# Expert-routed feed-forward, causal grouped attention, then the same feed-forward again

A Trainium2 kernel in raw Bass, and a series of changes to it. Each change is traced through the code, then its result is given.

The kernel normalises 2048 tokens, picks two of eight experts per token, sorts the pairs into 39 slots blocks of 128 rows, and adds each block's expert output into a DRAM tensor by indirect accumulating DMA. Causal attention follows: `project` builds the query, key and value stacks, and `attend` runs four query blocks of 512 rows, with `score` and `weigh` per unit and the output projection and next routing of the previous block popped from `extra`. The same routing and expert code then runs again on `out`. All addresses and PSUM banks are fixed by hand. Order between queues comes only from counting semaphores: `Queue.mark` adds 1 per marked engine instruction, `Landing.mark` adds 16 per DMA, and `Queue.need` waits for a count unless that queue has already waited for as much.

## The inputs

The reference program's inputs, by name, type and shape:

~~~text
L0_attn_x: float32 [1, 2048, 512]
L0_attn_wq: float32 [512, 512]
L0_attn_wk: float32 [512, 128]
L0_attn_wv: float32 [512, 128]
L0_attn_wo: float32 [512, 512]
L0_ffn_router_w: float32 [8, 512]
L0_ffn_w1: float32 [8, 512, 256]
L0_ffn_w2: float32 [8, 512, 256]
L0_ffn_w3: float32 [8, 256, 512]
~~~

## The kernel

This version passes the check below.

~~~python
from contextlib import ExitStack
import concourse.bass as bass
from concourse import mybir
P = 128
T = 2048
D = 512
NT = T // P
NE = 8
FF = 256
NJ = 39
NS = NJ * P
RW = 516
QH = 16
HD = 32
KVH = 4
NB = 4
BQ = 512
F32 = mybir.dt.float32
F32R = mybir.dt.float32r
BF16 = mybir.dt.bfloat16
I32 = mybir.dt.int32
U32 = mybir.dt.uint32
ALU = mybir.AluOpType
ACT = mybir.ActivationFunctionType
AX = mybir.AxisListType
C_ID = 0
C_PAD = 128
C_IOTA = 130
C_TRI8 = C_IOTA + P
C_THR = C_TRI8 + 64
C_IOTAJ = C_THR + 16
C_TOK = C_IOTAJ + NJ * NE
CW = C_TOK + 2 * NT
CB_U = 0
CB_ONE = 128
CB_MASK = 256
CBW = 768
KB1 = 1024
BASE = 16640
Q0 = BASE
Q1 = Q0 + 32 * KB1
Q3 = Q0 + 96 * KB1
A_K = Q0 + 128 * KB1
A_V = A_K + 32 * KB1
A_T = A_V + 8 * KB1
KEEP = 225600
NG = 5
class Queue:
    def __init__(self, nc, ctx, eng, name):
        self.e = eng
        self.s = ctx.enter_context(nc.semaphore(f"s_{name}"))
        self.n = 0
        self.seen = {}
    def need(self, *marks):
        for m in marks:
            if m is not None and self.seen.get(m[0].name, 0) < m[1]:
                self.e.wait_ge(m[0], m[1])
                self.seen[m[0].name] = m[1]
    def mark(self, ins):
        self.n += 1
        ins.then_inc(self.s, 1)
        return (self.s, self.n)
class Landing:
    def __init__(self, nc, ctx, name):
        self.s = ctx.enter_context(nc.semaphore(f"d_{name}"))
        self.n = 0
    def mark(self, ins):
        self.n += 16
        ins.then_inc(self.s, 16)
        return (self.s, self.n)
class Prog:
    pass
def setup(nc, ctx):
    g = Prog()
    g.nc = nc
    g.ctx = ctx
    g.pe = Queue(nc, ctx, nc.tensor, "pe")
    g.act = Queue(nc, ctx, nc.scalar, "act")
    g.dve = Queue(nc, ctx, nc.vector, "dve")
    g.pool = Queue(nc, ctx, nc.gpsimd, "pool")
    g.sp = Queue(nc, ctx, nc.sync, "sp")
    g.bank = [ctx.enter_context(nc.psum_tensor(f"bank{i}", [P, 2, 512], F32)) for i in range(4)]
    g.land = {}
    return g
def land(g, name):
    if name not in g.land:
        g.land[name] = Landing(g.nc, g.ctx, name)
    return g.land[name]
def bk(g, i):
    return g.bank[i // 2][:, i % 2, :]
class Area:
    def __init__(self, g, at, end):
        self.g, self.at, self.end = g, at, end
    def __call__(self, name, shape, dt=F32):
        n = 2 if dt == BF16 else 4
        for d in shape[1:]:
            n *= d
        t = self.g.nc.alloc_sbuf_tensor_at(name, shape, dt, offset=self.at)
        self.at += -(-n // 32) * 32
        assert self.at <= self.end, (name, self.at, self.end)
        return t
class Banks:
    def __init__(self, ids):
        self.ids, self.free, self.n = ids, [None] * len(ids), 0
    def take(self):
        self.n = (self.n + 1) % len(self.ids)
        return self.n, self.ids[self.n], self.free[self.n]
def rstd_of(g, var_eps, sd, y, t, ready):
    dve, act, nc = g.dve, g.act, g.nc
    act.need(ready)
    m = act.mark(nc.scalar.activation(sd, var_eps, ACT.Sqrt))
    dve.need(m)
    m = dve.mark(nc.vector.reciprocal(y, sd))
    dve.need(m)
    m = dve.mark(nc.vector.tensor_tensor(t, y, y, ALU.mult))
    dve.need(m)
    m = dve.mark(nc.vector.tensor_tensor(t, t, var_eps, ALU.mult))
    dve.need(m)
    m = dve.mark(nc.vector.tensor_scalar(t, t, -0.5, 1.5, ALU.mult, ALU.add))
    dve.need(m)
    return dve.mark(nc.vector.tensor_tensor(y, y, t, ALU.mult))
class Router:
    def __init__(self, g, f, area, small, xnd, RT):
        self.g, self.f, self.xnd, self.RT = g, f, xnd, RT
        self.XN = area(f"XN{f}", [P, 4, D])
        self.xT = area(f"xT{f}", [P, 2, D])
        self.st = small(f"st{f}", [P, 4, 6])
        self.mv = small(f"mv{f}", [P, 4, 2])
        self.sm = small(f"sm{f}", [P, 4, 4])
        self.LG = small(f"LG{f}", [P, NT, NE])
        self.M8 = small(f"M8{f}", [P, NT, 8])
        self.I8 = small(f"I8{f}", [P, NT, 8], U32)
        self.m_xn = None
        self.m_store = None
        self.m_tr = [None] * NT
        self.m_xT = [None] * NT
        self.m_lg = [None] * NT
        self.m_lc = [None] * NT
        self.m_ix = [None] * NT
    def norm(self, q, x4, ready):
        g, nc, dve = self.g, self.g.nc, self.g.dve
        st, mv, sm = self.st, self.mv, self.sm
        dve.need(*ready)
        for c in range(4):
            m = dve.mark(nc.vector.bn_stats(st[:, c, :], x4[:, c, :]))
        dve.need(m)
        for c in range(4):
            m = dve.mark(nc.vector.bn_aggr(mv[:, c, :], st[:, c, :]))
        dve.need(m)
        m = dve.mark(nc.vector.tensor_scalar(sm[:, 0, :], mv[:, :, 1], 1e-5, None, ALU.add))
        m = rstd_of(g, sm[:, 0, :], sm[:, 1, :], sm[:, 2, :], sm[:, 3, :], m)
        dve.need(m, self.m_store, self.m_tr[4 * q - 1] if q else None)
        for c in range(4):
            self.m_xn = dve.mark(nc.vector.tensor_scalar(self.XN[:, c, :], x4[:, c, :], mv[:, c, 0:1],
                                                         sm[:, 2, c:c + 1], ALU.subtract, ALU.mult))
        g.sp.need(self.m_xn)
        self.m_store = land(g, f"xn{self.f}").mark(nc.sync.dma_start(
            self.xnd[512 * q:512 * q + 512, :].rearrange("(i p) d -> p i d", p=P), self.XN[:]))
    def turn(self, i, banks):
        g, nc, pe, act = self.g, self.g.nc, self.g.pe, self.g.act
        n, w, free = banks.take()
        pe.need(self.m_xn, free, g.m_const)
        for k in range(4):
            ins = nc.tensor.transpose(bk(g, w)[:, k * P:k * P + P], self.XN[:, i % 4, k * P:k * P + P],
                                      g.K[:, C_ID:C_ID + P])
        self.m_tr[i] = pe.mark(ins)
        act.need(self.m_tr[i], self.m_lg[i - 2] if i >= 2 else None)
        self.m_xT[i] = banks.free[n] = act.mark(nc.scalar.copy(self.xT[:, i % 2, :], bk(g, w)))
    def logits(self, i, banks):
        g, nc, pe, dve = self.g, self.g.nc, self.g.pe, self.g.dve
        n, w, free = banks.take()
        pe.need(self.m_xT[i], free, g.m_rt)
        for k in range(4):
            ins = nc.tensor.matmul(bk(g, w)[:, 0:NE], self.xT[:, i % 2, k * P:k * P + P],
                                   self.RT[:, k * NE:k * NE + NE], start=(k == 0), stop=(k == 3))
        self.m_lg[i] = pe.mark(ins)
        dve.need(self.m_lg[i])
        self.m_lc[i] = banks.free[n] = dve.mark(nc.vector.tensor_copy(self.LG[:, i, :], bk(g, w)[:, 0:NE]))
    def best(self, q):
        g, nc, dve = self.g, self.g.nc, self.g.dve
        dve.need(self.m_lc[4 * q + 3])
        for i in range(4 * q, 4 * q + 4):
            m = dve.mark(nc.vector.max(self.M8[:, i, :], self.LG[:, i, :]))
        dve.need(m)
        for i in range(4 * q, 4 * q + 4):
            self.m_ix[i] = dve.mark(nc.vector.max_index(self.I8[:, i, :], self.M8[:, i, :], self.LG[:, i, :]))
def route(g, f, R, after):
    nc, pe, act, dve, sp = g.nc, g.pe, g.act, g.dve, g.sp
    big = Area(g, A_K, A_T)
    LL = big(f"LL{f}", [P, 2 * NT, P])
    HV = big(f"HV{f}", [P, 2 * NT, 3, NJ])
    K = big(f"KF{f}", [P, CW])
    small = g.small
    IF = small(f"IF{f}", [P, 2, NT])
    OH = small(f"OH{f}", [P, 2, NT, NE])
    A = small(f"A{f}", [P, NT, NE], BF16)
    cm = small(f"cm{f}", [P, NE, 16])
    tl = small(f"tl{f}", [P, NE])
    c8 = small(f"c8{f}", [P, NE, NE])
    ba = small(f"ba{f}", [P, NE])
    en = small(f"en{f}", [P, NE])
    SL = small(f"SL{f}", [P, NT, NE])
    SF = small(f"SF{f}", [P, 2 * NT])
    SI = small(f"SI{f}", [P, 2 * NT], I32)
    HI = small(f"HI{f}", [P, 2, 2 * NT], I32)
    HF = small(f"HF{f}", [P, 2, 2 * NT])
    cj = small(f"cj{f}", [P, NJ, NE])
    EF = small(f"EF{f}", [P, NJ])
    EI = small(f"EI{f}", [P, NJ], I32)
    wd = small(f"wd{f}", [P, 4, NT])
    WV = small(f"WV{f}", [P, 2, NT])
    TF = small(f"TF{f}", [P, NJ])
    TD = small(f"TD{f}", [P, NJ])
    TK = small(f"TK{f}", [P, NJ], U32)
    DI = small(f"DI{f}", [P, NJ], U32)
    DW = small(f"DW{f}", [P, NJ])
    M8, I8 = R.M8, R.I8
    sp.need(*after)
    m_k = land(g, f"k{f}").mark(nc.sync.dma_start(K[:], g.consts))
    dve.need(R.m_ix[NT - 1], *after)
    m_d = dve.mark(nc.vector.tensor_tensor(wd[:, 0, :], M8[:, :, 1], M8[:, :, 0], ALU.subtract))
    act.need(m_d)
    m_e = act.mark(nc.scalar.activation(wd[:, 1, :], wd[:, 0, :], ACT.Exp))
    m = dve.mark(nc.vector.tensor_copy(IF[:], I8[:, :, 0:2].rearrange("p i k -> p k i")))
    dve.need(m, m_k)
    m = dve.mark(nc.vector.tensor_tensor(
        OH[:], K[:, C_IOTA:C_IOTA + NE].unsqueeze(1).unsqueeze(1).to_broadcast([P, 2, NT, NE]),
        IF[:].unsqueeze(3).to_broadcast([P, 2, NT, NE]), ALU.is_equal))
    dve.need(m)
    m_A = dve.mark(nc.vector.tensor_tensor(A[:], OH[:, 0, :, :], OH[:, 1, :, :], ALU.add))
    pe.need(m_A, *after)
    one = g.KB[:, CB_ONE:CB_ONE + P]
    for i in range(NT):
        ins = nc.tensor.matmul(bk(g, 1)[:, 0:NE], one, A[:, i, :], start=(i == 0), stop=(i == NT - 1))
    m_n = pe.mark(ins)
    nc.tensor.matmul(bk(g, 0)[:, 0:P], g.KB[:, CB_U:CB_U + P], A[:].rearrange("p i e -> p (i e)"),
                     start=True, stop=False)
    for i in range(NT - 1):
        n = NT - 1 - i
        ins = nc.tensor.matmul(bk(g, 0)[:, (i + 1) * NE:P].rearrange("p (i e) -> p i e", e=NE), one,
                               A[:, i:i + 1, :].to_broadcast([P, n, NE]), start=False, stop=(i == NT - 2))
    m_rk = pe.mark(ins)
    dve.need(m_n)
    m = dve.mark(nc.vector.tensor_tensor(
        cm[:], bk(g, 1)[:, 0:NE].unsqueeze(2).to_broadcast([P, NE, 16]),
        K[:, C_THR:C_THR + 16].unsqueeze(1).to_broadcast([P, NE, 16]), ALU.is_gt))
    dve.need(m)
    m = dve.mark(nc.vector.tensor_reduce(tl[:], cm[:], AX.X, ALU.add))
    dve.need(m)
    m = dve.mark(nc.vector.tensor_tensor(
        c8[:], K[:, C_TRI8:C_TRI8 + 64].rearrange("p (a b) -> p a b", b=NE),
        tl[:].unsqueeze(1).to_broadcast([P, NE, NE]), ALU.mult))
    dve.need(m)
    m_ba = dve.mark(nc.vector.tensor_reduce(ba[:], c8[:], AX.X, ALU.add))
    dve.need(m_ba, m_rk)
    m = dve.mark(nc.vector.scalar_tensor_tensor(
        out=SL[:], in0=ba[:].unsqueeze(1).to_broadcast([P, NT, NE]), scalar=128.0,
        in1=bk(g, 0)[:, 0:P].rearrange("p (i e) -> p i e", e=NE), op0=ALU.mult, op1=ALU.add))
    dve.need(m)
    for k in range(2):
        m = dve.mark(nc.vector.tensor_tensor(OH[:, k], SL[:], OH[:, k], ALU.mult))
    dve.need(m)
    m = dve.mark(nc.vector.tensor_reduce(SF[:].rearrange("p (k i) -> p k i", k=2), OH[:], AX.X, ALU.add))
    dve.need(m)
    m = dve.mark(nc.vector.tensor_copy(SI[:], SF[:]))
    dve.need(m)
    nc.vector.tensor_scalar(HI[:, 0, :], SI[:], 7, None, ALU.logical_shift_right)
    m = dve.mark(nc.vector.tensor_scalar(HI[:, 1, :], SI[:], 127, None, ALU.bitwise_and))
    dve.need(m)
    m_hf = dve.mark(nc.vector.tensor_copy(HF[:], HI[:]))
    dve.need(m_e)
    m = dve.mark(nc.vector.tensor_scalar(wd[:, 2, :], wd[:, 1, :], 1.0, None, ALU.add))
    dve.need(m)
    m = dve.mark(nc.vector.reciprocal(wd[:, 3, :], wd[:, 2, :]))
    dve.need(m)
    m = dve.mark(nc.vector.tensor_tensor(wd[:, 0, :], wd[:, 1, :], wd[:, 3, :], ALU.mult))
    nc.vector.tensor_scalar(WV[:, 0, :], wd[:, 3, :], 0.5, None, ALU.mult)
    dve.need(m)
    m_w = dve.mark(nc.vector.tensor_scalar(WV[:, 1, :], wd[:, 0, :], 0.5, None, ALU.mult))
    dve.need(m_hf, m_w)
    iot = K[:, C_IOTA:C_IOTA + P]
    m = dve.mark(nc.vector.tensor_tensor(
        HV[:, :, 2, :], iot[:, 0:NJ].unsqueeze(1).to_broadcast([P, 2 * NT, NJ]),
        HF[:, 0, :].unsqueeze(2).to_broadcast([P, 2 * NT, NJ]), ALU.is_equal))
    dve.need(m)
    nc.vector.tensor_tensor(HV[:, :, 0, :], HV[:, :, 2, :],
                            K[:, C_TOK:C_TOK + 2 * NT].unsqueeze(2).to_broadcast([P, 2 * NT, NJ]), ALU.mult)
    m_hv = dve.mark(nc.vector.tensor_tensor(
        HV[:, :, 1, :], HV[:, :, 2, :],
        WV[:].rearrange("p k i -> p (k i)").unsqueeze(2).to_broadcast([P, 2 * NT, NJ]), ALU.mult))
    for q in range(4):
        m_ll = dve.mark(nc.vector.tensor_tensor(
            LL[:, 8 * q:8 * q + 8, :], iot.unsqueeze(1).to_broadcast([P, 8, P]),
            HF[:, 1, 8 * q:8 * q + 8].unsqueeze(2).to_broadcast([P, 8, P]), ALU.is_equal))
        pe.need(m_hv, m_ll)
        for n in range(8 * q, 8 * q + 8):
            ins = nc.tensor.matmul(bk(g, 2)[:, 0:3 * NJ], LL[:, n, :], HV[:, n, :, :].rearrange("p v j -> p (v j)"),
                                   start=(n == 0), stop=(n == 2 * NT - 1))
    m_sl = pe.mark(ins)
    m_en = dve.mark(nc.vector.tensor_tensor(en[:], ba[:], tl[:], ALU.add))
    dve.need(m_en)
    m = dve.mark(nc.vector.tensor_tensor(
        cj[:], K[:, C_IOTAJ:C_IOTAJ + NJ * NE].rearrange("p (j e) -> p j e", e=NE),
        en[:].unsqueeze(1).to_broadcast([P, NJ, NE]), ALU.is_ge))
    dve.need(m)
    m = dve.mark(nc.vector.tensor_reduce(EF[:], cj[:], AX.X, ALU.add))
    dve.need(m)
    m = dve.mark(nc.vector.tensor_scalar(EF[:], EF[:], float(NE - 1), None, ALU.min))
    dve.need(m)
    m_EI = dve.mark(nc.vector.tensor_copy(EI[:], EF[:]))
    dve.need(m_sl)
    ps = bk(g, 2)
    nc.vector.tensor_copy(TF[:], ps[:, 0:NJ])
    nc.vector.tensor_copy(DW[:], ps[:, NJ:2 * NJ])
    m = dve.mark(nc.vector.tensor_scalar(TD[:], ps[:, 2 * NJ:3 * NJ], K[:, C_PAD + 1:C_PAD + 2], K[:, C_PAD:C_PAD + 1],
                                         ALU.mult, ALU.add))
    dve.need(m)
    m_TK = dve.mark(nc.vector.tensor_copy(TK[:], TF[:]))
    m_DI = dve.mark(nc.vector.tensor_tensor(DI[:], TD[:], TF[:], ALU.add))
    return TK, DI, DW, EI, m_TK, m_DI, m_EI
def experts(g, f, acc, acc_ready, xnd, W12, W3, w_ready, routed, m_store):
    nc, pe, act, dve, pool = g.nc, g.pe, g.act, g.dve, g.pool
    TK, DI, DW, EI, m_TK, m_DI, m_EI = routed
    ident = g.K[:, C_ID:C_ID + P]
    t = Area(g, A_T, A_T + 30 * KB1)
    XG = t(f"XG{f}", [P, NG, D])
    XGT = t(f"XGT{f}", [P, 2, D])
    G1 = t(f"G1{f}", [P, 2, FF])
    GG = t(f"GG{f}", [P, 2, FF])
    GT = t(f"GT{f}", [P, 2, FF])
    Y = t(f"Y{f}", [P, 3, D])
    m_xg = [None] * NJ
    m_T = [None] * NJ
    m_xgt = [None] * NJ
    m_H = [None] * NJ
    m_gg = [None] * NJ
    m_gt = [None] * NJ
    m_G = [None] * NJ
    m_Yp = [None] * NJ
    m_Y = [None] * NJ
    m_add = [None] * NJ
    ev = [None] * NJ
    at = lambda ms, j: ms[j] if 0 <= j < len(ms) else None
    def gather(j):
        pool.need(m_TK, m_DI, m_store, at(m_T, j - NG))
        m_xg[j] = land(g, f"xg{j % NG}").mark(nc.gpsimd.indirect_dma_start(
            out=XG[:, j % NG, :], out_offset=None, in_=xnd[:, :],
            in_offset=bass.IndirectOffsetOnAxis(ap=TK[:, j:j + 1], axis=0)))
    def transp(j):
        pe.need(m_xg[j], at(m_xgt, j - 1), m_DI)
        for k in range(4):
            ins = nc.tensor.transpose(bk(g, 0)[:, k * P:k * P + P], XG[:, j % NG, k * P:k * P + P], ident)
        m_T[j] = pe.mark(ins)
        act.need(m_T[j], at(m_H, j - 2))
        m_xgt[j] = act.mark(nc.scalar.copy(XGT[:, j % 2, :], bk(g, 0)))
    def up(j):
        pe.need(m_EI, w_ready)
        ev[j] = nc.tensor.value_load(EI[0:1, j:j + 1], min_val=0, max_val=NE - 1)
        pe.need(m_xgt[j], at(m_gg, j - 2))
        for k in range(4):
            ins = nc.tensor.matmul(bk(g, 2 + j % 2), XGT[:, j % 2, k * P:k * P + P],
                                   W12[:, bass.ds(ev[j] * 2048 + k * 512, 512)], start=(k == 0), stop=(k == 3))
        m_H[j] = pe.mark(ins)
        act.need(m_H[j], at(m_gg, j - 2))
        m = act.mark(nc.scalar.activation(G1[:, j % 2, :], bk(g, 2 + j % 2)[:, 0:FF], ACT.Silu))
        dve.need(m, at(m_G, j - 2))
        m_gg[j] = dve.mark(nc.vector.tensor_tensor(GG[:, j % 2, :], G1[:, j % 2, :],
                                                   bk(g, 2 + j % 2)[:, FF:2 * FF], ALU.mult))
    def gtr(j):
        pe.need(m_gg[j], at(m_gt, j - 1))
        for k in range(2):
            ins = nc.tensor.transpose(bk(g, 1)[:, k * P:k * P + P], GG[:, j % 2, k * P:k * P + P], ident)
        m_G[j] = pe.mark(ins)
        dve.need(m_G[j], at(m_Yp, j - 2))
        m_gt[j] = dve.mark(nc.vector.tensor_copy(GT[:, j % 2, :], bk(g, 1)[:, 0:FF]))
    def down(j):
        pe.need(m_gt[j], at(m_Y, j - 2))
        for k in range(2):
            ins = nc.tensor.matmul(bk(g, 4 + j % 2), GT[:, j % 2, k * P:k * P + P],
                                   W3[:, bass.ds(ev[j] * 1024 + k * 512, 512)], start=(k == 0), stop=(k == 1))
        m_Yp[j] = pe.mark(ins)
        dve.need(m_Yp[j], at(m_add, j - 3))
        m_Y[j] = dve.mark(nc.vector.tensor_scalar(Y[:, j % 3, :], bk(g, 4 + j % 2), DW[:, j:j + 1], None, ALU.mult))
        pool.need(m_Y[j], at(m_add, j - 1), *acc_ready)
        m_add[j] = land(g, f"add{f}").mark(nc.gpsimd.indirect_dma_start(
            out=acc[:, :], out_offset=bass.IndirectOffsetOnAxis(ap=DI[:, j:j + 1], axis=0),
            in_=Y[:, j % 3, :], in_offset=None, compute_op=ALU.add))
    for j in range(NG - 1):
        gather(j)
    transp(0)
    for j in range(NJ + 1):
        if j < NJ:
            up(j)
        if j >= 1:
            gtr(j - 1)
        if j + 1 < NJ:
            transp(j + 1)
        if j + NG - 1 < NJ:
            gather(j + NG - 1)
        if j >= 1:
            down(j - 1)
    return m_add[NJ - 1]
def project(g, x1, x1_done, wq, wk, wv, rope, state):
    nc, pe, act, dve, sp = g.nc, g.pe, g.act, g.dve, g.sp
    ident = g.K[:, C_ID:C_ID + P]
    Qs, Ks, V = state
    t = Area(g, A_T, KEEP)
    WQ = t("WQ", [P, 4, 768])
    X = t("XA", [P, 3, D])
    cs = t("cs", [P, 3, 64])
    xT = t("xTA", [P, 2, D])
    t1 = t("t1", [P, 640])
    t2 = t("t2", [P, 640])
    N = t("NA", [P, 20, 96], F32R)
    st = t("stA", [P, 6])
    mv = t("mvA", [P, 3, 2])
    sm = t("smA", [P, 4])
    Nf = N[:].bitcast(F32)
    for q in (sp, dve, act, pe):
        q.need(*x1_done)
    m_w = None
    for ap, o, n in ((wq, 0, 512), (wk, 512, 128), (wv, 640, 128)):
        m_w = land(g, "wqkv").mark(nc.sync.dma_start(WQ[:, :, o:o + n], ap.rearrange("(k p) n -> p k n", p=P)))
    m_x = [None] * NT
    m_cs = [None] * NT
    m_xT = [None] * NT
    m_tr = [None] * NT
    m_P = [None] * NT
    m_rope = [None] * NT
    m_v = [None] * NT
    m_N = [None] * NT
    m_T = [None] * NT
    m_ev = {}
    m_xn = [None] * NT
    at = lambda ms, j: ms[j] if 0 <= j < len(ms) else None
    hd = lambda ap: ap.rearrange("p (h d) -> p h d", d=HD)
    m_one = dve.mark(nc.vector.memset(Ks[96:98, :, :].bitcast(F32), 1.0))
    def load(i):
        b = i % 3
        sp.need(at(m_tr, i - 3), at(m_rope, i - 3))
        m_x[i] = land(g, f"xa{b}").mark(nc.sync.dma_start(X[:, b, :], x1[i * P:i * P + P, :]))
        m_cs[i] = land(g, f"cs{b}").mark(nc.sync.dma_start(cs[:, b, :], rope[i * P:i * P + P, :]))
    def norm(i):
        b = i % 3
        dve.need(m_x[i])
        m = dve.mark(nc.vector.bn_stats(st[:], X[:, b, :]))
        dve.need(m)
        m = dve.mark(nc.vector.bn_aggr(mv[:, b, :], st[:]))
        dve.need(m)
        m = dve.mark(nc.vector.tensor_scalar(sm[:, 0:1], mv[:, b, 1:2], 1e-5, None, ALU.add))
        m = rstd_of(g, sm[:, 0:1], sm[:, 1:2], sm[:, 2:3], sm[:, 3:4], m)
        dve.need(m)
        m_xn[i] = dve.mark(nc.vector.tensor_scalar(X[:, b, :], X[:, b, :], mv[:, b, 0:1], sm[:, 2:3],
                                                   ALU.subtract, ALU.mult))
    def transp(i):
        pe.need(m_xn[i], at(m_xT, i - 1))
        for k in range(4):
            ins = nc.tensor.transpose(bk(g, 4)[:, k * P:k * P + P], X[:, i % 3, k * P:k * P + P], ident)
        m_tr[i] = pe.mark(ins)
        act.need(m_tr[i], at(m_P, i - 2))
        m_xT[i] = act.mark(nc.scalar.copy(xT[:, i % 2, :], bk(g, 4)))
    def qkv(i):
        pe.need(m_w, m_xT[i], at(m_rope, i - 2), at(m_v, i - 2))
        for o, n in ((0, 512), (512, 256)):
            for k in range(4):
                ins = nc.tensor.matmul(g.bank[i % 2][:, o // 512, 0:n], xT[:, i % 2, k * P:k * P + P],
                                       WQ[:, k, o:o + n], start=(k == 0), stop=(k == 3))
        m_P[i] = pe.mark(ins)
    def rope_split(i):
        b = i % 3
        flat = g.bank[i % 2][:].rearrange("p a n -> p (a n)")
        qk = hd(flat[:, 0:640])
        turn = lambda lo: cs[:, b, lo:lo + 16].unsqueeze(1).to_broadcast([P, 20, 16])
        dve.need(m_P[i], m_cs[i], at(m_N, i - 1))
        nc.vector.tensor_tensor(hd(t1[:]), qk, cs[:, b, 0:32].unsqueeze(1).to_broadcast([P, 20, HD]), ALU.mult)
        nc.vector.tensor_tensor(hd(t2[:])[:, :, 0:16], qk[:, :, 16:32], turn(32), ALU.mult)
        m_rope[i] = dve.mark(nc.vector.tensor_tensor(hd(t2[:])[:, :, 16:32], qk[:, :, 0:16], turn(48), ALU.mult))
        act.need(m_rope[i])
        m_v[i] = act.mark(nc.scalar.copy(V[:, i, :], flat[:, 640:768]))
        dve.need(m_rope[i])
        m_r = dve.mark(nc.vector.tensor_tensor(t1[:], t1[:], t2[:], ALU.add))
        r = hd(t1[:])
        act.need(m_r, at(m_T, i - 1))
        nc.scalar.copy(N[:, 0:16, 0:64].rearrange("p h (a d) -> p h a d", a=2),
                       r[:, 0:16, :].unsqueeze(2).to_broadcast([P, 16, 2, HD]))
        m_hi = act.mark(nc.scalar.copy(N[:, 16:20, :].rearrange("p h (a d) -> p h a d", d=HD)[:, :, 0:3:2, :],
                                       r[:, 16:20, :].unsqueeze(2).to_broadcast([P, 4, 2, HD])))
        if i + 2 < NT:
            norm(i + 2)
        dve.need(m_r, m_hi, at(m_T, i - 1))
        nc.vector.tensor_tensor(N[:, 0:16, 64:96], r[:, 0:16, :], Nf[:, 0:16, 0:32], ALU.subtract)
        m_N[i] = dve.mark(nc.vector.tensor_tensor(N[:, 16:20, 32:64], r[:, 16:20, :], Nf[:, 16:20, 0:32],
                                                  ALU.subtract))
    ring = Banks([5, 6, 7])
    def stack(i):
        pe.need(m_N[i])
        for q in range(5):
            n, w, free = ring.take()
            pe.need(free)
            for h in range(4):
                ins = nc.tensor.transpose(bk(g, w)[0:96, h * P:h * P + P], Nf[:, 4 * q + h, :], ident)
            m_T[i] = pe.mark(ins)
            src = bk(g, w)[0:96, :].rearrange("p (h n) -> p h n", h=4)
            if q < 4:
                dst = Qs[i // 4][0:96, 4 * q:4 * q + 4, (i % 4) * P:(i % 4) * P + P]
            else:
                dst = Ks[0:96, :, i * P:i * P + P]
            if q != 2:
                act.need(m_T[i])
                ring.free[n] = m_ev[(i, q)] = act.mark(nc.scalar.copy(dst, src))
            else:
                dve.need(m_T[i])
                ring.free[n] = m_ev[(i, q)] = dve.mark(nc.vector.tensor_copy(dst, src))
    load(0)
    load(1)
    load(2)
    norm(0)
    norm(1)
    transp(0)
    for i in range(NT + 1):
        if i < NT:
            qkv(i)
        if i >= 1:
            stack(i - 1)
        if i + 1 < NT:
            transp(i + 1)
        if i < NT:
            rope_split(i)
        if i + 3 < NT:
            load(i + 3)
    return [m_one, m_v[NT - 1]] + [m_ev[(NT - 1, q)] for q in range(5)]
def attend(g, state, ready, x1, wo, out, make_router):
    nc, pe, act, dve, pool, sp = g.nc, g.pe, g.act, g.dve, g.pool, g.sp
    ident = g.K[:, C_ID:C_ID + P]
    mask = g.KB[:, CB_MASK:CB_MASK + 512]
    Qs, Ks, V = state
    t = Area(g, A_T, KEEP)
    WO = t("WO", [P, 4, D])
    PP = [t(f"PP{i}", [P, 2, BQ]) for i in range(3)]
    OT = t("OT", [P, 4, BQ])
    RC = t("RC", [P, BQ])
    mT = t("mT", [32, BQ], F32R)
    ones = t("ones", [P, HD])
    PM = t("PM", [P, 64, 4])
    M2 = t("M2", [P, 4, QH, 2], F32R)
    NM = t("NM", [P, 64])
    M2f = M2[:].bitcast(F32)
    low = Area(g, Q0, Q1)
    XO = low("XO", [P, 4, D])
    R = make_router(low)
    scale = float(HD) ** -0.5
    for q in (sp, dve, act, pe, pool):
        q.need(*ready)
    m_wo = land(g, "wo").mark(nc.sync.dma_start(WO[:], wo.rearrange("(k p) n -> p k n", p=P)))
    m_ones = dve.mark(nc.vector.memset(ones[:], 1.0))
    spare = Banks([6, 7])
    m_m = [None] * NB
    m_mt = [None]
    def top(b, h, c, k):
        i, w, free = spare.take()
        n = BQ if k < b else (c + 1) * P
        pe.need(free)
        m = pe.mark(nc.tensor.matmul(bk(g, w)[:, 0:n], Qs[b][0:96, h, c * P:c * P + P],
                                     Ks[0:96, h // 4, k * BQ:k * BQ + n], start=True, stop=True))
        dve.need(m, m_mt[0])
        dst = PM[:, h * 4 + c, k:k + 1]
        if k < b:
            spare.free[i] = dve.mark(nc.vector.tensor_reduce(dst, bk(g, w)[:, 0:n], AX.X, ALU.max))
        else:
            spare.free[i] = dve.mark(nc.vector.tensor_tensor_reduce(
                out=bk(g, w)[:, 0:n], in0=bk(g, w)[:, 0:n], in1=mask[:, BQ - n:BQ], scale=1.0,
                scalar=-3.0e38, op0=ALU.add, op1=ALU.max, accum_out=dst))
    def turn(b):
        dve.need(*spare.free)
        m = dve.mark(nc.vector.tensor_reduce(NM[:], PM[:, :, 0:b + 1], AX.X, ALU.max, negate=True))
        dve.need(m, m_mt[0])
        nm = NM[:].rearrange("p (h c) -> p c h", c=4)
        m = dve.mark(nc.vector.tensor_copy(M2[:, :, :, 0], nm))
        dve.need(m)
        m = dve.mark(nc.vector.tensor_tensor(M2[:, :, :, 1], nm, M2f[:, :, :, 0], ALU.subtract))
        i, w, free = spare.take()
        pe.need(m, free)
        for c in range(4):
            ins = nc.tensor.transpose(bk(g, w)[0:32, c * P:c * P + P],
                                      M2f[:, c, :, :].rearrange("p h a -> p (h a)"), ident)
        m_mt[0] = pe.mark(ins)
        dve.need(m_mt[0], m_m[b - 1] if b else None)
        spare.free[i] = dve.mark(nc.vector.tensor_copy(mT[:], bk(g, w)[0:32, :]))
        sp.need(spare.free[i])
        for h in range(QH):
            m_m[b] = land(g, f"m{b}").mark(nc.sync.dma_start(
                Qs[b][96:98, h, :].bitcast(F32), mT[2 * h:2 * h + 2, :].bitcast(F32)))
    units = [(b, p, k) for b in range(NB) for p in range(8) for k in range(4 * b + 4)]
    uid = {u: n for n, u in enumerate(units)}
    m_S = {}
    m_E = {}
    m_P = {}
    m_free = {}
    m_norm = {}
    m_proj = [None] * NB
    m_add = [None] * NB
    m_x2 = [None] * NB
    def first(b, k):
        return max(0, k - 4 * b) * P
    def score(u):
        b, p, k = u
        n = uid[u]
        o = first(b, k)
        ps = g.bank[n % 2]
        pe.need(m_m[b], m_E.get(n - 2))
        for h in range(2):
            ins = nc.tensor.matmul(ps[:, h, o:BQ], Ks[0:98, p // 2, k * P:k * P + P],
                                   Qs[b][0:98, 2 * p + h, o:BQ], start=True, stop=True)
        m_S[n] = pe.mark(ins)
        act.need(m_S[n], m_P.get(n - 3))
        m_E[n] = act.mark(nc.scalar.activation(PP[n % 3][:, :, o:BQ], ps[:, :, o:BQ], ACT.Exp, scale=scale))
        if k >= 4 * b:
            pool.need(m_E[n])
            m_mask[n] = pool.mark(nc.gpsimd.affine_select(
                out=PP[n % 3][:, :, o:o + P], in_=PP[n % 3][:, :, o:o + P], pattern=[[0, 2], [1, P]],
                compare_op=ALU.is_ge, fill=0.0, base=0, channel_multiplier=-1))
    m_mask = {}
    def weigh(u):
        b, p, k = u
        n = uid[u]
        o = first(b, k)
        last = k == 4 * b + 3
        w = 4 + p % 2
        pe.need(m_E[n], m_mask.get(n), m_ones, m_free.get((b, p - 2) if p >= 2 else (b - 1, p + 6)))
        vo = 64 * (p % 2)
        ro = 64 - vo
        for lhs, at in ((V[:, k, (p // 2) * HD:(p // 2) * HD + HD], vo), (ones[:], ro)):
            for h in range(2):
                ins = nc.tensor.matmul(bk(g, w)[at + 32 * h:at + 32 * h + 32, o:BQ], lhs, PP[n % 3][:, h, o:BQ],
                                       start=(k == 0), stop=last)
        m_P[n] = pe.mark(ins)
        if last:
            q = p // 2
            act.need(m_P[n], m_proj[b - 1] if b else None, m_norm.get((b, q - 1) if q else (b - 1, 3)))
            nc.scalar.copy(RC[vo:vo + 64, :], bk(g, w)[ro:ro + 64, :])
            m_free[(b, p)] = act.mark(nc.scalar.copy(OT[vo:vo + 64, q, :], bk(g, w)[vo:vo + 64, :]))
            if p % 2:
                dve.need(m_free[(b, p)])
                m = dve.mark(nc.vector.reciprocal(RC[:], RC[:]))
                dve.need(m)
                m_norm[(b, q)] = dve.mark(nc.vector.tensor_tensor(OT[:, q, :], OT[:, q, :], RC[:], ALU.mult))
    def residual(b):
        sp.need(m_S[uid[(0, 7, 3)]], R.m_xn, m_x2[b - 1] if b else None)
        return land(g, "xo").mark(nc.sync.dma_start(
            XO[:], x1[BQ * b:BQ * b + BQ, :].rearrange("(i p) d -> p i d", p=P)))
    def proj(b, c, m_xo):
        i, w, free = spare.take()
        pe.need(free, m_wo, m_norm[(b, 3)])
        for k in range(4):
            ins = nc.tensor.matmul(bk(g, w), OT[:, k, c * P:c * P + P], WO[:, k, :], start=(k == 0), stop=(k == 3))
        m_proj[b] = pe.mark(ins)
        dve.need(m_proj[b], m_xo)
        m_add[b] = spare.free[i] = dve.mark(nc.vector.tensor_tensor(XO[:, c, :], bk(g, w), XO[:, c, :], ALU.add))
    def store(b):
        sp.need(m_add[b])
        m_x2[b] = land(g, "x2").mark(nc.sync.dma_start(
            out[BQ * b:BQ * b + BQ, :].rearrange("(i p) d -> p i d", p=P), XO[:]))
        R.norm(b, XO, [m_add[b]])
    def finish(b):
        m_xo = residual(b)
        todo = [lambda c=c: proj(b, c, m_xo) for c in range(4)] + [lambda: store(b)]
        for c in range(4):
            todo.append(lambda c=c: R.turn(4 * b + c, spare))
            todo.append(lambda c=c: R.logits(4 * b + c, spare))
        return todo + [lambda: R.best(b)]
    tops = lambda b: [(b, h, c, k) for h in range(QH) for c in range(4) for k in range(b + 1)]
    for x in tops(0):
        top(*x)
    turn(0)
    n = 0
    extra = []
    for b in range(NB):
        mine = [u for u in units if u[0] == b]
        ahead = tops(b + 1) if b + 1 < NB else []
        done = 0
        for j, u in enumerate(mine):
            score(u)
            want = min(len(ahead), -(-len(ahead) * (j + 1) // (len(mine) - 5)))
            if done < want:
                top(*ahead[done])
                done += 1
            if extra:
                extra.pop(0)()
            if n >= 1:
                weigh(units[n - 1])
            while done < want:
                top(*ahead[done])
                done += 1
            if j == 2 and b:
                extra += finish(b - 1)
            if ahead and j == len(mine) - 5:
                turn(b + 1)
            n += 1
    weigh(units[-1])
    for x in extra + finish(NB - 1):
        x()
    return R, m_x2, m_S[uid[(2, 7, 11)]], m_S[uid[units[-1]]]
def load_up(g, eng, f, W12, w1, w2):
    for e in range(NE):
        for h, w in enumerate((w1, w2)):
            m = land(g, f"w{f}").mark(eng.dma_start(
                W12[:, e * 2048:e * 2048 + 2048].rearrange("p (k h f) -> p k h f", k=4, h=2)[:, :, h, :],
                w[e].rearrange("(k p) f -> p k f", p=P)))
    return m
def load_down(g, eng, f, W3, w3):
    for e in range(NE):
        m = land(g, f"w{f}").mark(eng.dma_start(
            W3[:, e * 1024:e * 1024 + 1024].rearrange("p (k n) -> p k n", k=2),
            w3[e].rearrange("(k p) n -> p k n", p=P)))
    return m
def build(nc, a, out, parts="fAF"):
    ctx = ExitStack()
    with ctx:
        g = setup(nc, ctx)
        pe, sp, act, dve, pool = g.pe, g.sp, g.act, g.dve, g.pool
        x = a["L0_attn_x"].rearrange("b t d -> (b t) d")
        xnd = [nc.dram_tensor(f"xn_{f}", [T, D], F32, kind="Internal").ap() for f in range(2)]
        x1 = nc.dram_tensor("x1", [T + P, D], F32, kind="Internal").ap()
        x1 = out if parts == "f" else x1
        ctx.enter_context(nc.sbuf_tensor("fence", [P, (229344 - BASE) // 4 - 8], F32))
        keep = Area(g, KEEP, 229344)
        g.consts = a["consts"]
        g.K = keep("K", [P, C_PAD + 2])
        g.KB = keep("KB", [P, CBW], BF16)
        RT = keep("RT", [P, 4 * NE])
        W = lambda f: (nc.alloc_sbuf_tensor_at(f"W12_{f}", [P, NE * 2048], F32, offset=Q1),
                       nc.alloc_sbuf_tensor_at(f"W3_{f}", [P, NE * 1024], F32, offset=Q3))
        xa = Area(g, A_K, A_T)
        X = xa("X0", [P, NT, D])
        Z = xa("Z", [P, D])
        m_x = []
        for q in range(4):
            m_x.append(land(g, f"x{q}").mark(nc.sync.dma_start(
                X[:, 4 * q:4 * q + 4, :], x[512 * q:512 * q + 512, :].rearrange("(i p) d -> p i d", p=P))))
            if q == 0:
                land(g, "k").mark(nc.sync.dma_start(g.K[:], a["consts"][:, 0:C_PAD + 2]))
                g.m_const = land(g, "k").mark(nc.sync.dma_start(g.KB[:], a["consts_b"]))
                g.m_rt = land(g, "rt").mark(nc.sync.dma_start(
                    RT[:].rearrange("p (k e) -> p k e", e=NE), a["router_t"].rearrange("(k p) e -> p k e", p=P)))
        W12, W3 = W(0)
        pool.need(m_x[3])
        load_up(g, nc.gpsimd, 0, W12, a["L0_ffn_w1"], a["L0_ffn_w2"])
        m_w = load_down(g, nc.gpsimd, 0, W3, a["L0_ffn_w3"])
        m_z = dve.mark(nc.vector.memset(Z[:], 0.0))
        low = Area(g, Q0, Q1)
        R = Router(g, 0, low, low, xnd[0], RT)
        banks = Banks(list(range(8)))
        for q in range(4):
            R.norm(q, X[:, 4 * q:4 * q + 4, :], [m_x[q]])
            sp.need(m_x[q])
            m_acc = [land(g, "acc").mark(nc.sync.dma_start(
                x1[512 * q:512 * q + 512, :].rearrange("(i p) d -> p i d", p=P), X[:, 4 * q:4 * q + 4, :]))]
            R.turn(4 * q, banks)
            for i in range(4 * q, 4 * q + 4):
                if i % 4 < 3:
                    R.turn(i + 1, banks)
                R.logits(i, banks)
            R.best(q)
        sp.need(m_z)
        m_acc.append(land(g, "dump").mark(nc.sync.dma_start(x1[T:T + P, :], Z[:])))
        if parts != "f":
            m_acc[1] = land(g, "dump").mark(nc.sync.dma_start(out[T:T + P, :], Z[:]))
        g.small = Area(g, A_T + 26 * KB1, KEEP)
        routed = route(g, 0, R, [R.m_xn, *m_acc, *banks.free])
        m_f1 = experts(g, 0, x1, m_acc, xnd[0], W12, W3, m_w, routed, R.m_store)
        if parts == "f":
            sp.need(m_f1)
            return
        Qs = [nc.alloc_sbuf_tensor_at(f"Qs{b}", [P, QH, BQ], F32R, offset=Q0 + 32 * KB1 * b) for b in range(NB)]
        Ks = nc.alloc_sbuf_tensor_at("Ks", [P, KVH, T], F32R, offset=A_K)
        V = nc.alloc_sbuf_tensor_at("V", [P, NT, P], F32, offset=A_V)
        ready = project(g, x1, [m_f1], a["L0_attn_wq"], a["L0_attn_wk"], a["L0_attn_wv"], a["rope"], (Qs, Ks, V))
        R, m_x2, m_up, m_down = attend(g, (Qs, Ks, V), ready, x1, a["L0_attn_wo"], out,
                                       lambda area: Router(g, 1, area, area, xnd[1], RT))
        W12, W3 = W(1)
        sp.need(m_up)
        load_up(g, nc.sync, 1, W12, a["L0_ffn_w1"], a["L0_ffn_w2"])
        sp.need(m_down)
        m_w = load_down(g, nc.sync, 1, W3, a["L0_ffn_w3"])
        g.small = Area(g, A_T + 26 * KB1, KEEP)
        after = [R.m_xn, m_x2[-1], R.m_ix[NT - 1], R.m_lg[NT - 1], R.m_store]
        routed = route(g, 1, R, after)
        m_f2 = experts(g, 1, out, m_x2, xnd[1], W12, W3, m_w, routed, R.m_store)
        sp.need(m_f2)
def consts():
    import numpy as np
    k = np.zeros((P, CW), np.float32)
    k[:, C_ID:C_ID + P] = np.eye(P)
    k[:, C_PAD] = T + np.arange(P)
    k[:, C_PAD + 1] = -k[:, C_PAD]
    k[:, C_IOTA:C_IOTA + P] = np.arange(P)
    k[:, C_TRI8:C_TRI8 + 64] = (np.arange(NE)[None, :] < np.arange(NE)[:, None]).reshape(1, 64)
    k[:, C_THR:C_THR + 16] = 128 * np.arange(16)
    k[:, C_IOTAJ:C_IOTAJ + NJ * NE] = np.repeat(np.arange(NJ), NE)
    k[:, C_TOK:C_TOK + 2 * NT] = np.arange(P)[:, None] + P * (np.arange(2 * NT) % NT)[None, :]
    return k
def consts_b():
    import numpy as np
    from concourse import mybir as mb
    kb = np.zeros((P, CBW), np.float32)
    kb[:, CB_U:CB_U + P] = np.triu(np.ones((P, P)), 1)
    kb[:, CB_ONE:CB_ONE + P] = 1.0
    kb[:, CB_MASK + 384:CB_MASK + 512] = np.triu(np.full((P, P), -1e30), 1)
    return kb.astype(mb.dt.np(mb.dt.bfloat16))
def rope_table():
    import numpy as np
    fr = np.float32(1.0) / np.float32(10000.0) ** (np.arange(0, HD, 2, dtype=np.float32) / np.float32(HD))
    ang = np.arange(T, dtype=np.float32)[:, None] * fr[None, :].astype(np.float32)
    c, s = np.cos(ang), np.sin(ang)
    return np.concatenate([c, c, -s, s], axis=1).astype(np.float32)
def kernel(**inputs):
    import numpy as np
    import concourse.bacc as bacc
    from concourse import mybir as mb
    from concourse.bass_utils import run_bass_kernel_spmd
    arrays = {k: np.ascontiguousarray(v) for k, v in inputs.items() if k != "L0_ffn_router_w"}
    arrays["router_t"] = np.ascontiguousarray(np.asarray(inputs["L0_ffn_router_w"]).T)
    arrays["consts"] = consts()
    arrays["consts_b"] = consts_b()
    arrays["rope"] = rope_table()
    nc = bacc.Bacc("TRN2", target_bir_lowering=False, num_devices=1)
    aps = {n: nc.dram_tensor(n, v.shape, mb.dt.from_np(v.dtype), kind="ExternalInput").ap() for n, v in arrays.items()}
    out = nc.dram_tensor("out", [T + P, D], mb.dt.float32, kind="ExternalOutput").ap()
    build(nc, aps, out)
    r = run_bass_kernel_spmd(nc, [arrays], core_ids=[0])
    return r.results[0]["out"][:T].reshape(1, T, D)
~~~

## The check

Each version is built for the chip and then run in the instruction-level simulator with its race detector on. The run must end, and the outputs must be finite and agree with the reference within bounds. A version can fail by a data race (a PSUM bank conflict among them), a semaphore race, a deadlock, NaN or inf, wrong values, a read of memory that it has not written, or a refusal by the build. The simulator fills memory that was never written with NaN and refuses most reads of bytes that still belong to an earlier tile.

## Change 1, to the kernel above

~~~diff
--- before.py
+++ after.py
@@ -750,11 +750,12 @@
         low = Area(g, Q0, Q1)
         R = Router(g, 0, low, low, xnd[0], RT)
         banks = Banks(list(range(8)))
+        m_acc = []
         for q in range(4):
             R.norm(q, X[:, 4 * q:4 * q + 4, :], [m_x[q]])
             sp.need(m_x[q])
-            m_acc = [land(g, "acc").mark(nc.sync.dma_start(
-                x1[512 * q:512 * q + 512, :].rearrange("(i p) d -> p i d", p=P), X[:, 4 * q:4 * q + 4, :]))]
+            m_acc.append(land(g, "acc").mark(nc.sync.dma_start(
+                x1[512 * q:512 * q + 512, :].rearrange("(i p) d -> p i d", p=P), X[:, 4 * q:4 * q + 4, :])))
             R.turn(4 * q, banks)
             for i in range(4 * q, 4 * q + 4):
                 if i % 4 < 3:
~~~

The change creates `m_acc` once before the loop over `q` and appends the mark of each store into `x1`, where it used to keep only the latest mark. Two things are to be checked: whether each count of the `acc` semaphore that a queue waits for identifies which stores have landed, and whether the marks left in `m_acc` after `m_acc[1] = ...` cover every store into `x1` and `out`.

After the zero stores `m_acc` holds `acc` 16, `dump` 32, `acc` 48, `acc` 64, `dump` 16, and `need` takes them in that order. SP issues `xn` store 0, `acc` store 0, `xn` store 1 and so on, then both zero stores. Each has 128 partitions outermost, so it uses all 16 DMA engines. The Trainium skill's page "DMA: Bandwidth & Descriptors" states that a semaphore increment lands only after every earlier write from its engine.

Before `R.norm` writes `XN` for `q` = 3, DVE waits for `xn` 48, whose store follows `acc` store 1. SP waits for the resulting `m_xn`, so `acc` is known to be at 32 when 16 is asked for. The zero stores follow all four `acc` stores, so `dump` 32 puts `acc` at 64 before 48 is asked for. PE and Pool follow DVE through `m_A` and `m_Y`. No count is ambiguous.

`m_acc[1] = ...` removes only `acc` 32. `acc` 64 is the total of four stores and `dump` 32 the total of two; `dump` 16 is skipped through `seen`. Every store is covered.

Verdict: it passes the check.

Result: the version passed the check.

## Change 2, to the kernel above

~~~diff
--- before.py
+++ after.py
@@ -389,10 +389,10 @@
         gather(j)
     transp(0)
     for j in range(NJ + 1):
+        if j >= 1:
+            gtr(j - 1)
         if j < NJ:
             up(j)
-        if j >= 1:
-            gtr(j - 1)
         if j + 1 < NJ:
             transp(j + 1)
         if j + NG - 1 < NJ:
@@ -554,6 +554,7 @@
     m_wo = land(g, "wo").mark(nc.sync.dma_start(WO[:], wo.rearrange("(k p) n -> p k n", p=P)))
     m_ones = dve.mark(nc.vector.memset(ones[:], 1.0))
     spare = Banks([6, 7])
+    tops = lambda b: [(b, h, c, k) for h in range(QH) for c in range(4) for k in range(b + 1)]
     m_m = [None] * NB
     m_mt = [None]
     def top(b, h, c, k):
@@ -629,10 +630,12 @@
         pe.need(m_E[n], m_mask.get(n), m_ones, m_free.get((b, p - 2) if p >= 2 else (b - 1, p + 6)))
         vo = 64 * (p % 2)
         ro = 64 - vo
-        for lhs, at in ((V[:, k, (p // 2) * HD:(p // 2) * HD + HD], vo), (ones[:], ro)):
-            for h in range(2):
-                ins = nc.tensor.matmul(bk(g, w)[at + 32 * h:at + 32 * h + 32, o:BQ], lhs, PP[n % 3][:, h, o:BQ],
-                                       start=(k == 0), stop=last)
+        for h in range(2):
+            nc.tensor.matmul(bk(g, w)[vo + 32 * h:vo + 32 * h + 32, o:BQ], V[:, k, (p // 2) * HD:(p // 2) * HD + HD],
+                             PP[n % 3][:, h, o:BQ], start=(k == 0), stop=last)
+        for h in range(2):
+            ins = nc.tensor.matmul(bk(g, w)[ro + 32 * h:ro + 32 * h + 32, o:BQ], ones[:],
+                                   PP[n % 3][:, h, o:BQ], start=(k == 0), stop=last)
         m_P[n] = pe.mark(ins)
         if last:
             q = p // 2
@@ -668,7 +671,6 @@
             todo.append(lambda c=c: R.turn(4 * b + c, spare))
             todo.append(lambda c=c: R.logits(4 * b + c, spare))
         return todo + [lambda: R.best(b)]
-    tops = lambda b: [(b, h, c, k) for h in range(QH) for c in range(4) for k in range(b + 1)]
     for x in tops(0):
         top(*x)
     turn(0)
@@ -677,25 +679,28 @@
     for b in range(NB):
         mine = [u for u in units if u[0] == b]
         ahead = tops(b + 1) if b + 1 < NB else []
+        stops = 2 * (len(mine) - 6)
         done = 0
-        for j, u in enumerate(mine):
-            score(u)
-            want = min(len(ahead), -(-len(ahead) * (j + 1) // (len(mine) - 5)))
-            if done < want:
-                top(*ahead[done])
-                done += 1
-            if extra:
-                extra.pop(0)()
-            if n >= 1:
-                weigh(units[n - 1])
+        def fill(stop):
+            nonlocal done
+            want = min(len(ahead), -(-len(ahead) * stop // stops))
             while done < want:
                 top(*ahead[done])
                 done += 1
-            if j == 2 and b:
+        for j, u in enumerate(mine):
+            score(u)
+            fill(2 * j + 1)
+            if extra and j % 2:
+                extra.pop(0)()
+            if n >= 2:
+                weigh(units[n - 2])
+            fill(2 * j + 2)
+            if j == 3 and b:
                 extra += finish(b - 1)
             if ahead and j == len(mine) - 5:
                 turn(b + 1)
             n += 1
+    weigh(units[-2])
     weigh(units[-1])
     for x in extra + finish(NB - 1):
         x()
~~~

The change issues `gtr(j - 1)` before `up(j)`, runs `weigh` two units behind `score`, spaces the `top` calls through `fill`, and pops `extra` on odd `j` only. Two things are to be checked: whether `score` waits for the last read of `PP[n % 3]` before rewriting it, and whether all four `proj` calls of a block read `OT` before `weigh` overwrites it for the next block.

`score` issues the Exp into `PP[n % 3]` after `act.need(m_S[n], m_P.get(n - 3))`. With `weigh` two units behind, `weigh` of unit n - 3 was traced in the preceding iteration, so `m_P[n - 3]` exists. ACT therefore waits for the last matmul that reads the buffer, and this place holds.

In block 1 each `p` has 8 units, and `p` = 0 ends at `j` = 7. `finish(0)` enters `extra` at the end of `j` = 3, and only odd `j` pop it, so the four `proj` calls come at `j` = 5, 7, 9 and 11. At `j` = 9, after the third, `weigh` takes the unit of `j` = 7, where `last` is true. It waits for `m_proj[0]`, which then is the mark of `proj` with `c` = 2, and ACT copies into `OT[0:64, 0, :]`.

The fourth `proj` at `j` = 11 reads `OT[:, 0, 384:512]` for block 0. Its PE waits on ACT reach only the Exp scored at `j` = 9, ahead of that copy on ACT. The read of `OT` races with the write, and the write belongs to the next block.

Verdict: it fails with a data race.

Result: the version failed with a data race.

~~~text
RaceCondition: Single-core race (core 0)
READ(OT_5289) without proper synchronization with prior op WRITE(OT_5289) which is Activation instruction #303, but this READ is only synchronized with Activation instructions through #301.
Prior Instruction I-6837 : ACT TensorCopy out=[dt.float32@OT_5289_set:[[2048, 64], [1, 512]]] in=[dt.float32@bank2_set:[[1024, 64], [1, 512]]]  update:S[s_act]++1
Current Instruction I-6881 :  PE Matmult wait:S[s_dve]>=730 out=[dt.float32@bank3_set+512:[[1024, 128], [1, 512]]] in=[dt.float32@WO_5285_set:[[2048, 128], [1, 512]], dt.float32@OT_5289_set+384:[[2048, 128], [1, 128]]] start_tensor_calc=True stop_tensor_calc=False tile_size=(128, 128) tile_position=(0, 0) 
~~~

## Change 3, on top of change 1

~~~diff
--- before.py
+++ after.py
@@ -765,7 +765,7 @@
         sp.need(m_z)
         m_acc.append(land(g, "dump").mark(nc.sync.dma_start(x1[T:T + P, :], Z[:])))
         if parts != "f":
-            m_acc[1] = land(g, "dump").mark(nc.sync.dma_start(out[T:T + P, :], Z[:]))
+            m_acc.append(land(g, "dump").mark(nc.sync.dma_start(out[T:T + P, :], Z[:])))
         g.small = Area(g, A_T + 26 * KB1, KEEP)
         routed = route(g, 0, R, [R.m_xn, *m_acc, *banks.free])
         m_f1 = experts(g, 0, x1, m_acc, xnd[0], W12, W3, m_w, routed, R.m_store)
~~~

The change appends the mark of the zero store into `out` to `m_acc`, where it used to assign it to `m_acc[1]`. Two things are to be checked: whether every count of the `acc` semaphore waited for through `m_acc` identifies which of the four stores have landed, and whether every count of the `dump` semaphore so waited for identifies which of the two zero stores has landed.

`m_acc` is now `acc` 16, 32, 48, 64, then `dump` 16, 32, and `sp.need(*after)` in `route` takes them in that order. SP has already waited for the `m_xn` of `q` = 3, which DVE wrote after waiting for `xn` 48. That `xn` store follows `acc` store 1, and each engine's increment lands after its earlier writes, so counts 16 and 32 are known to be reached.

Nothing waited for so far follows `acc` store 2: the last `m_store` is needed only in `experts`. Stores 2 and 3 may both be in flight, each adding 1 from each of 16 engines. Eight engines may have posted both and eight neither, which is 32 + 16 = 48. The Trainium skill's page "DMA: Bandwidth & Descriptors" warns of this for two DMAs sharing one semaphore. In the version it starts from, `dump` 32 came before this wait; here SP's wait for `acc` 48 is ambiguous.

`dump` 16, with both zero stores in flight, is a second fault, met later in the list. On a chip the data stays safe, because the same `need` goes on to `acc` 64 and `dump` 32.

Verdict: it fails with a semaphore race.

Result: the version failed with a semaphore race.

~~~text
SemaphoreRace: SP (I-521) waits for semaphore $113 d_acc >= 48, which can be met by SP (I-325) (incremented it to 48) and also by SP (I-422) (incremented it to 64): on hardware the wait may pass after either.
~~~

## Change 4, to the kernel above

~~~diff
--- before.py
+++ after.py
@@ -750,6 +750,7 @@
         low = Area(g, Q0, Q1)
         R = Router(g, 0, low, low, xnd[0], RT)
         banks = Banks(list(range(8)))
+        m_acc = []
         for q in range(4):
             R.norm(q, X[:, 4 * q:4 * q + 4, :], [m_x[q]])
             sp.need(m_x[q])
@@ -764,7 +765,7 @@
         sp.need(m_z)
         m_acc.append(land(g, "dump").mark(nc.sync.dma_start(x1[T:T + P, :], Z[:])))
         if parts != "f":
-            m_acc[1] = land(g, "dump").mark(nc.sync.dma_start(out[T:T + P, :], Z[:]))
+            m_acc.append(land(g, "dump").mark(nc.sync.dma_start(out[T:T + P, :], Z[:])))
         g.small = Area(g, A_T + 26 * KB1, KEEP)
         routed = route(g, 0, R, [R.m_xn, *m_acc, *banks.free])
         m_f1 = experts(g, 0, x1, m_acc, xnd[0], W12, W3, m_w, routed, R.m_store)
~~~

The change sets `m_acc` to an empty list before the loop over `q` and appends the mark of the zero store into `out`, where it used to replace `m_acc[1]`. Two things are to be checked: whether the `acc` mark in `m_acc` after the loop covers all four stores into `x1`, and whether each `dump` count waited for identifies which zero store has landed.

The new `m_acc = []` stands before the loop, but each trip still runs `m_acc = [land(g, "acc").mark(...)]` and replaces the list. After four trips it holds one mark, `acc` 64. Four stores add 16 each and nothing else increments `acc`, so 64 is reached only when all four have landed. This place holds.

Next the list takes `dump` 16 for the zero store into `x1[T:T + P, :]` and `dump` 32 for the one into `out[T:T + P, :]`. SP issues both back to back, with no wait between. In `route`, `sp.need(*after)` asks for `R.m_xn`, `acc` 64 and then `dump` 16; the first two say nothing about the zero stores.

Each zero store adds 1 from each of 16 DMA engines that finish independently. Eight engines that have posted both increments, with eight that have posted none, already make 16. SP's wait for `dump` 16 therefore does not say which store has landed, and it is a semaphore race. A chip's data would not be harmed, since the same `need` then waits for `dump` 32.

Verdict: it fails with a semaphore race.

Result: the version failed with a semaphore race.

~~~text
SemaphoreRace: SP (I-519) waits for semaphore $114 d_dump >= 16, which can be met by SP (I-486) (incremented it to 16) and also by SP (I-487) (incremented it to 32): on hardware the wait may pass after either.
~~~
